# A change to a kernel

A Trainium2 kernel in raw Bass. Each change is traced through the code before it is run; then its result is given, and at the end why.

## The inputs

From the reference program:

~~~python
kernel_name = 'mk_seq_preln_d1_jaxref_r4_292138'
_drawn_inputs = setup_inputs
def setup_inputs(seed: int=0):
    np.random.seed(seed)
    _w = jnp.asarray
    def _L0_attn_setup():
        import jax, jax.numpy as jnp
        import numpy as np
        DIM = 256
        N_HEADS = 16
        HEAD_DIM = DIM // N_HEADS
        D_LATENT = 64
        B, T = (1, 1024)
        key = jax.random.key(seed)
        ks = jax.random.split(key, 6)
        s = 0.02
        return {'x': jax.random.normal(ks[0], (B, T, DIM), dtype=jnp.float32), 'W_DKV': jax.random.normal(ks[1], (DIM, D_LATENT), dtype=jnp.float32) * s, 'W_UK': jax.random.normal(ks[2], (D_LATENT, DIM), dtype=jnp.float32) * s, 'W_UV': jax.random.normal(ks[3], (D_LATENT, DIM), dtype=jnp.float32) * s, 'W_UQ': jax.random.normal(ks[4], (DIM, DIM), dtype=jnp.float32) * s, 'W_O': jax.random.normal(ks[5], (DIM, DIM), dtype=jnp.float32) * s}
    _L0_attn_in = _L0_attn_setup()
    def _L0_ffn_setup():
        import jax, jax.numpy as jnp
        import numpy as np
        D_MODEL = 256
        D_FF = 512
        NUM_EXPERTS = 8
        TOP_K = 2
        BATCH, SEQ = (2, 512)
        key = jax.random.key(seed)
        ks = jax.random.split(key, 5)
        s = 0.02
        x = jax.random.normal(ks[0], (BATCH, SEQ, D_MODEL), jnp.float32)
        Wr = jax.random.normal(ks[1], (D_MODEL, NUM_EXPERTS), jnp.float32) * s
        temp = jnp.ones((1,), jnp.float32)
        W1 = jax.random.normal(ks[2], (NUM_EXPERTS, D_MODEL, 2 * D_FF), jnp.float32) * s
        b1 = jnp.zeros((NUM_EXPERTS, 2 * D_FF), jnp.float32)
        W2 = jax.random.normal(ks[3], (NUM_EXPERTS, D_FF, D_MODEL), jnp.float32) * s
        b2 = jnp.zeros((NUM_EXPERTS, D_MODEL), jnp.float32)
        return {'x': x, 'Wr': Wr, 'temp': temp, 'W1': W1, 'b1': b1, 'W2': W2, 'b2': b2}
    _L0_ffn_in = _L0_ffn_setup()
    _d = {'L0_attn_x': _L0_attn_in['x'], 'L0_attn_W_DKV': _L0_attn_in['W_DKV'], 'L0_attn_W_UK': _L0_attn_in['W_UK'], 'L0_attn_W_UV': _L0_attn_in['W_UV'], 'L0_attn_W_UQ': _L0_attn_in['W_UQ'], 'L0_attn_W_O': _L0_attn_in['W_O'], 'L0_ffn_Wr': _L0_ffn_in['Wr'], 'L0_ffn_temp': _L0_ffn_in['temp'], 'L0_ffn_W1': _L0_ffn_in['W1'], 'L0_ffn_b1': _L0_ffn_in['b1'], 'L0_ffn_W2': _L0_ffn_in['W2'], 'L0_ffn_b2': _L0_ffn_in['b2']}
    _x0 = _d['L0_attn_x']
    _d['L0_attn_x'] = jax.random.normal(jax.random.fold_in(jax.random.key(seed), 1), (4, 1024, 256), dtype=_x0.dtype)
    del _x0
    return _d
def setup_inputs(seed=0):
    import zlib
    import numpy as np
    out = dict(_drawn_inputs(seed))
    spreads = {'L0_ffn_b1': (0.0, 0.8), 'L0_ffn_b2': (0.0, 0.8)}
    factors = {'L0_attn_W_DKV': 8.0,
     'L0_attn_W_UK': 8.0,
     'L0_attn_W_UV': 8.0,
     'L0_attn_W_UQ': 8.0,
     'L0_attn_W_O': 8.0,
     'L0_ffn_W1': 3.029,
     'L0_ffn_W2': 3.007}
    for name, (base, spread) in spreads.items():
        noise = np.random.default_rng([zlib.crc32(name.encode()), seed]).standard_normal(out[name].shape)
        drawn = base * np.exp(spread * noise) if base else spread * noise
        out[name] = jnp.asarray(drawn.astype(out[name].dtype))
    for name, factor in factors.items():
        out[name] = (out[name] * factor).astype(out[name].dtype)
    return out
~~~

## The kernel

This version passes the check below. Parts that the changes do not touch are left out, as marked.

~~~python
from contextlib import ExitStack
import concourse.bass as bass
from concourse import mybir
F32 = mybir.dt.float32
F32R = mybir.dt.float32r
BF16 = mybir.dt.bfloat16
I32 = mybir.dt.int32
ALU = mybir.AluOpType
ACT = mybir.ActivationFunctionType
AX = mybir.AxisListType
P = 128
BATCH, SEQ, D = 4, 1024, 256
NTOK = BATCH * SEQ
DC = D // P
LAT = 64
HEADS, HD = 16, 16
QUAD = 4
NQUAD = BATCH * HEADS // QUAD
CHUNK = 512
NCHUNK = NTOK // CHUNK
TPC = CHUNK // P
QT = SEQ // P
EPS = 1e-5
SCALE = HD ** -0.5
EXPERTS, TOP, FF = 8, 2, 512
FC = FF // P
PARTS = 2
ROW_TILE = 64
STACK = 3 * HD
# ... lines 30 to 33 left out
HALF = 512
PER_HALF = HALF // P
UNITS = QT + PER_HALF
PROB_BLOCKS = [(0, 0), (1, 0), (2, 0), (3, 0), (0, 1), (1, 1), (2, 1), (3, 1), (4, 1), (5, 1), (6, 1), (7, 1)]
MAX_BLOCKS = [(1, 0), (2, 0), (3, 0), (4, 0), (0, 0), (5, 0), (4, 1), (6, 0), (5, 1), (6, 1), (7, 0), (7, 1)]
# ... lines 39 to 41 left out
    j, half = PROB_BLOCKS[u]
    first = max(0, j * P - half * HALF)
    return j, half, first, HALF - first, j >= half * PER_HALF
def max_unit(u):
    i, half = MAX_BLOCKS[u]
# ... lines 47 to 59 left out
RING = 4
NM, NS = 3, 3
NP = 16
LEAD = UNITS + 4
LAG = 2
TURN = 2
TOTAL = NQUAD * UNITS
PER_QUAD = UNITS * QUAD
# ... lines 68 to 74 stand in the diff
GROUP_END = [max(k for k, group in enumerate(GROUP_OF) if group == n) for n in range(9)]
# ... lines 76 to 86 stand in the diff
def at_chunk(step, first, count):
# ... lines 88 to 100 stand in the diff
        if at_chunk(step, 0, CHUNK_STEPS):
# ... lines 102 to 104 left out
        if at_route(step, ADD_AT, 2 * PAIRS) and at_route(step, ADD_AT, 2 * PAIRS)[1] % 2 == 0:
            b, k = at_route(step, ADD_AT, 2 * PAIRS)
            groups.append((step, ("add", b, k // 2)))
        if at_route(step, NORMAL_AT, PAIRS):
# ... lines 109 to 116 stand in the diff
SLOT_TILES = (TOP * NTOK + EXPERTS * (P - 1)) // P
# ... lines 118 to 123 left out
OUT_ROWS = NTOK + P
def fused_phase(nc, dram, x, w_dkv, w_uk, w_uv, w_uq, w_o, w_r, temp, w1, w2, out, arena, tables_of):
    BIG = 3.0e38
# ... lines 127 to 129 left out
    for step in range(TOTAL + TURN + 1):
# ... lines 131 to 135 left out
    aux_at = {group: k for k, (_, group) in enumerate(aux_groups())}
    with ExitStack() as ctx:
        def sb(name, shape, dt=F32):
            return ctx.enter_context(nc.sbuf_tensor(name, shape, dt))
        def ps(name, shape, dt=F32):
            return ctx.enter_context(nc.psum_tensor(name, shape, dt))
        def sem(name):
            return ctx.enter_context(nc.semaphore(name))
        def several(make, n, name, *rest):
            return [make(f"{name}{p}", *rest) for p in range(n)]
        q_st = [stacks[:, w, :, :] for w in range(RING)]
# ... lines 147 to 150 left out
        ident = sb("b_ident", [P, P])
# ... lines 152 to 156 left out
        max_rows = several(sb, 2, "b_max_rows", [PARTS * HT, P])
        ctx_out = several(sb, 2, "b_ctx_out", [P, SEQ])
# ... lines 159 to 173 left out
        part = several(sb, 2, "a_part", [P, PARTS, CHUNK], F32R)
        v_out = several(sb, 2, "a_v", [P, 2, D])
        wo = sb("c_wo", [P, DC, D])
        wr = sb("c_wr", [P, DC, EXPERTS])
        temp_in = sb("c_temp", [P, 1])
        inv_temp = sb("c_inv_temp", [P, 1])
        den_in = sb("c_den_in", [P, P])
        inv_den = sb("c_inv_den", [P, P])
        spread = sb("c_spread", [P, DC, SEQ])
# ... lines 183 to 191 left out
        first_row = sb("c_first_row", [P, BT, ROW])
        second_row = sb("c_second_row", [P, BT, ROW])
# ... lines 194 to 197 left out
        order = sb("r_order", tokens)
        logits = sb("r_logits", tokens)
        rank = sb("r_rank", tokens)
        second = sb("r_second", tokens)
        one_hot = several(sb, 2, "r_one_hot", tokens)
        picked = sb("r_picked", tokens)
        top = several(sb, 2, "r_top", [P, BT])
        key = sb("r_key", [P, BT])
        gap = sb("r_gap", [P, BT])
        power = sb("r_power", [P, BT])
        total = sb("r_total", [P, BT])
        slot_f = sb("r_slot_f", [P, BT])
        slot = several(sb, 2, "r_slot", [P, TOP, BT], I32)
# ... lines 211 to 216 stand in the diff
        scan_ones = sb("r_scan_ones", [P, EXPERTS * BT])
        running = sb("r_running", [P, EXPERTS, BT])
        at_slot = sb("r_at_slot", [P, EXPERTS, BT])
        count = sb("r_count", [P, EXPERTS])
        start = sb("r_start", [P, EXPERTS])
        base = sb("r_base", [P, EXPERTS])
        region = sb("r_region", [P, EXPERTS])
# ... lines 224 to 234 left out
        max_ps = several(ps, NM, "b_max_ps", [P, HALF])
        prob_ps = several(ps, NS, "b_prob_ps", [P, HALF])
# ... lines 237 to 248 stand in the diff
        zeroed = sem("a_zeroed")
# ... lines 250 to 278 left out
        aux_ps_ok = sem("x_aux_ps_ok")
        aux_copied = sem("x_aux_copied")
# ... lines 281 to 291 left out
        rows_ok = sem("b_rows_ok")
        rows_in = several(sem, RING, "b_rows_in")
# ... lines 294 to 298 left out
        ctx_st = several(sem, 2, "b_ctx_st")
        small_in = sem("c_small_in")
# ... lines 301 to 303 left out
        inv_den_ok = sem("c_inv_den_ok")
        inv_st = sem("c_inv_st")
        spread_in = sem("c_spread_in")
# ... lines 307 to 313 left out
        xn2_ok = sem("c_xn2_ok")
        copy_ok = sem("c_copy_ok")
        gap_ok = sem("r_gap_ok")
        power_ok = sem("r_power_ok")
        chosen_ok = sem("r_chosen_ok")
        route_chain = sem("r_route_chain")
        slot_ok = sem("r_slot_ok")
# ... lines 321 to 326 stand in the diff
        late_stats_ok = sem("l_stats_ok")
# ... lines 328 to 339 left out
        def _(sp):
# ... lines 341 to 365 left out
            def load_stack(g):
                b, w = divmod(g, RING)
                if g >= RING:
                    sp.wait_ge(prob_sc_ok, PER_QUAD * (g - RING + 1))
                c, first = divmod(w * QUAD, P // HD)
                if b == 0:
                    sp.wait_ge(start_part_st[c], 16 * 4)
                elif w == 0:
                    for p in range(2):
                        sp.wait_ge(part_st[p], 16 * 2 * DC * b)
                for stack, parts, runs in ((q_st[w], dram["q_parts"], Q_RUNS), (k_st[w], dram["k_parts"], K_RUNS)):
                    rows = parts[c].rearrange("g (r j s) n -> s (g r) j n", r=HD, s=2)
                    for s in range(2):
                        for to, start, n in runs:
                            to += s * ROW_TILE
                            sp.dma_start(stack[to:to + n * HD, :, :].bitcast(F32),
                                         rows[s][start:start + n * HD, first // 2:first // 2 + QUAD // 2,
                                                 b * SEQ:(b + 1) * SEQ]).then_inc(stack_ok[w], 16)
            def load_v(g):
# ... lines 385 to 390 left out
                if g:
# ... lines 392 to 418 stand in the diff
            def spread_den(b):
                sp.wait_ge(inv_den_ok, b + 1)
                if b:
                    sp.wait_ge(heads_ok, 2 * DC * b)
                sp.dma_start(dram["inv"][b * HEADS:(b + 1) * HEADS, :].rearrange("h (t n) -> (h t) n", n=P),
                             inv_den[:]).then_inc(inv_st, 16)
                sp.wait_ge(inv_st, 16 * (b + 1))
                for c in range(DC):
                    first = b * HEADS + c * (P // HD)
                    sp.dma_start(spread[:, c, :], dram["inv"][first:first + P // HD, :].unsqueeze(1).to_broadcast(
                        [P // HD, HD, SEQ])).then_inc(spread_in, 16)
            def load_x2(b):
                if b:
                    sp.wait_ge(xn2_ok, BT * b)
                    sp.wait_ge(x2_st, 16 * b)
                sp.dma_start(x2[:], x[b * SEQ:(b + 1) * SEQ, :].rearrange("(t p) d -> p t d", p=P)).then_inc(
                    x2_in, 16)
# ... lines 436 to 459 left out
            for n in range(4):
# ... lines 461 to 469 stand in the diff
                for j in range(2 * DC):
# ... lines 471 to 474 left out
                if s == UNITS:
                    sp.wait_ge(pad_row_ok, 1)
                    sp.dma_start(out[NTOK:OUT_ROWS, :], pad_row[:, 0:D]).then_inc(spare_st, 16)
# ... lines 478 to 488 stand in the diff
                g, u = divmod(s - LEAD - LAG - UNITS - 1, UNITS)
                if u == 0 and 0 <= g < NQUAD:
                    store_ctx(g)
# ... lines 492 to 507 stand in the diff
                sp.dma_start(w2_sb[:, e, :, :], w2[e].rearrange("(f p) n -> p f n", p=P)).then_inc(w_in[e], 16)
            sp.wait_ge(late_x2_ok, PAIRS)
            sp.dma_start(out[LATE * SEQ:BATCH * SEQ, :].rearrange("(t p) d -> p t d", p=P), x2[:]).then_inc(x2_st, 16)
# ... lines 511 to 517 left out
        def _(pool):
# ... lines 519 to 589 left out
            def second_weights(b):
                pool.wait_ge(slot_ok, TOP * b + 1)
                if b:
                    pool.wait_ge(second_in_slot, 16 * BT * b)
                nc.gpsimd.tensor_copy(second_row[:, :, ROW_W], second_weight[b % 2][:]).then_inc(second_ok, 1)
                nc.gpsimd.tensor_copy(second_row[:, :, ROW_ID].bitcast(I32), token_id[b % 2][:]).then_inc(second_ok, 1)
            def scatter(b, n):
                k, t = divmod(n, BT)
                row, done = (first_row, first_in_slot) if k == 0 else (second_row, second_in_slot)
                if n == 0:
                    pool.wait_ge(xn2_ok, BT * (b + 1))
# ... lines 601 to 615 stand in the diff
                    nc.gpsimd.tensor_copy(
                        wuq_rh[:, d, m * P:(m + 1) * P].rearrange("p (r h) -> p r h", r=HD),
                        wuq[:, d, m * P:(m + 1) * P].rearrange("p (h r) -> p r h", r=HD)).then_inc(w_order_ok, 1)
# ... lines 619 to 622 left out
            for c in range(2):
                tiles_of = slice(c * TPC, (c + 1) * TPC)
# ... lines 625 to 631 stand in the diff
                    pool.wait_ge(var_ok, chunk - 1)
# ... lines 633 to 638 left out
                for t in range(PAIRS):
                    if at_route(s, ADD_AT + 2 * t + 2):
                        residual(at_route(s, ADD_AT + 2 * t + 2)[0], t)
                if at_route(s, NORMAL_AT - 2):
# ... lines 643 to 652 stand in the diff
                unit = s - LEAD
# ... lines 654 to 663 left out
        def _(dve):
            done = {norm_chain: 0, norm2_chain: 0, route_chain: 0}
            def then(ins, on):
                done[on] += 1
                ins.then_inc(on, 1)
                dve.wait_ge(on, done[on])
            def wide(ap, n=EXPERTS):
                return ap.unsqueeze(2).to_broadcast([P, ap.shape[1], n])
# ... lines 672 to 712 left out
            def invert(b):
                dve.wait_ge(den_in_ok, 16 * (b + 1))
                if b:
                    dve.wait_ge(inv_st, 16 * b)
                nc.vector.reciprocal(inv_den[:], den_in[:]).then_inc(inv_den_ok, 1)
# ... lines 718 to 749 left out
            def start_rest(n):
                dve.wait_ge(start_hi_ok, n + 1)
                nc.vector.tensor_tensor(start_part[n][:, 1, :].bitcast(F32R), start_ps[(6 + n) % 8][:],
                                        start_part[n][:, 0, :], ALU.subtract).then_inc(start_lo_ok, 1)
            def late_heads(k):
# ... lines 755 to 764 stand in the diff
                dve.wait_ge(late_proj_ok, t + 1)
# ... lines 766 to 783 left out
            def batch_norm(b):
# ... lines 785 to 832 stand in the diff
                    nc.vector.tensor_copy(slot[b % 2][:, k, :], slot_f[:]).then_inc(slot_ok, 1)
# ... lines 834 to 868 left out
            nc.vector.tensor_copy(start_ckvT[:, CHUNK:2 * CHUNK], start_ps[5][0:LAT, :]).then_inc(start_ckvT_ok[1], 1)
# ... lines 870 to 878 stand in the diff
                    combine(NQUAD - 1, s - TOTAL)
                if at_chunk(s, -7, 1):
                    chunk_norm(at_chunk(s, -7, 1)[0])
                if at_chunk(s, -3, 2):
# ... lines 883 to 890 stand in the diff
                if at_route(s, NORMAL_AT - 3):
                    batch_norm(at_route(s, NORMAL_AT - 3)[0])
                if at_route(s, NORMAL_AT - 1, 2):
# ... lines 894 to 906 stand in the diff
            for t in range(PAIRS):
# ... lines 908 to 910 left out
            for t in range(BT):
# ... lines 912 to 921 stand in the diff
# ... lines 922 to 945 left out
            def normal_copied(b, t):
                act.wait_ge(aux_ps_ok, aux_at["normal", b, t] + 1)
# ... lines 948 to 962 stand in the diff
                act.wait_ge(rows_ps_ok, g + 1)
# ... lines 964 to 969 stand in the diff
# ... lines 970 to 973 left out
            def aux_copies(s):
                if at_chunk(s, 0, CHUNK_STEPS) and at_chunk(s, 0, CHUNK_STEPS)[1] in GROUP_END:
                    project_copied(*at_chunk(s, 0, CHUNK_STEPS))
                if at_route(s, ADD_AT, 2 * PAIRS) and at_route(s, ADD_AT, 2 * PAIRS)[1] % 2:
                    b, k = at_route(s, ADD_AT, 2 * PAIRS)
# ... lines 979 to 984 stand in the diff
# ... lines 985 to 996 left out
            def late_turned(t):
                act.wait_ge(late_xT_ps_ok, t + 1)
                nc.scalar.activation(normalT[:, 2 * t:2 * t + 2, :, :].rearrange("p t c n -> p (t c n)"),
                                     late_ps[t][:], ACT.Copy).then_inc(late_xnT_ok[0], 1)
            act.dma_start(wuq, w_uq.rearrange("(c p) n -> p c n", p=P)).then_inc(w_order_in, 16)
# ... lines 1002 to 1007 stand in the diff
            nc.scalar.activation(start_ckvT[:, 0:CHUNK], start_ps[4][0:LAT, :], ACT.Copy).then_inc(start_ckvT_ok[0], 1)
# ... lines 1009 to 1012 left out
# ... lines 1013 to 1027 stand in the diff
                    if q == 2:
# ... lines 1029 to 1037 stand in the diff
                if place[item] < NM:
# ... lines 1039 to 1152 left out
            def counts(b):
                pe.wait_ge(aux_copied, aux_at["count", b])
                pe.wait_ge(chosen_ok, b + 1)
# ... lines 1156 to 1161 stand in the diff
                if at_route(s, ADD_AT, 2 * PAIRS):
                    heads_added(*at_route(s, ADD_AT, 2 * PAIRS))
                if at_route(s, NORMAL_AT, PAIRS):
# ... lines 1165 to 1172 stand in the diff
                    for t in range(TPC):
# ... lines 1174 to 1197 left out
            def start_values(n):
                pe.wait_ge(start_lo_ok, n + 1)
                for i in range(2):
                    t = 2 * n + i
# ... lines 1202 to 1207 stand in the diff
                    for c in range(DC):
# ... lines 1209 to 1231 left out
            for n in range(4):
# ... lines 1233 to 1240 stand in the diff
                for q in range(QUAD):
                    n = s * QUAD + q
                    if s < TOTAL:
# ... lines 1244 to 1253 stand in the diff
                late_normal(t)
# ... lines 1255 to 1259 left out
def expert_phase(nc, dram, arena, b_dram, tables_of, out):
    with ExitStack() as ctx:
        def sb(name, shape, dt=F32):
            return ctx.enter_context(nc.sbuf_tensor(name, shape, dt))
        def ps(name, shape, dt=F32):
            return ctx.enter_context(nc.psum_tensor(name, shape, dt))
        def sem(name):
            return ctx.enter_context(nc.semaphore(name))
        U, B = SLOT_UNROLL, ROW_BUFS
# ... lines 1269 to 1272 left out
        ident = sb("e_ident", [P, P])
# ... lines 1274 to 1286 left out
        rows_ok = [sem(f"e_rows_ok{n}") for n in range(B)]
# ... lines 1288 to 1322 left out
        def _(sp):
            for e in range(EXPERTS):
# ... lines 1325 to 1330 stand in the diff
                sp.sem_inc(w_ready, 1)
# ... lines 1332 to 1466 left out
def build(nc, x, w_dkv, w_uk, w_uv, w_uq, w_o, w_r, temp, w1, b1, w2, b2, out):
    dram = {
        "q_parts": nc.dram_tensor("q_parts", [DC, PARTS, P, NTOK], F32).ap(),
# ... lines 1470 to 1506 left out
~~~

## The check

Each version is built for the chip and then run in the instruction-level simulator with its race detector on. The run must end, and the outputs must be finite and agree with the reference within bounds. A version can fail by a data race, a semaphore race, a deadlock, NaN or inf, wrong values, a read of memory that it has not written, or a refusal by the build. The simulator fills memory that was never written with NaN and refuses most reads of bytes that still belong to an earlier tile.

## Change 1, to the kernel above

~~~diff
--- before.py
+++ after.py
@@ -68,7 +68,8 @@
 PERIOD = PER_QUAD
 COMBINE_STEPS = 3
 HT = QUAD * QT
-CHUNK_AT = [7, 19]
+CHUNK_AT = [7, 20]
+FIRST_CHUNK_AT = [17, 29]
 CHUNK_STEPS = 12
 GROUP_OF = [0, 1, 2, 2, 3, 3, 4, 4, 5, 6, 7, 8]
 TURN_GROUPS, LATENT_GROUP, QK_GROUP, V_GROUP = DC, 2, 3, 7
@@ -76,11 +77,13 @@
 SPLIT_AT = [6, 8, 9, 10]
 BT = SEQ // P
 PAIRS = BT // 2
-HEADS_AT, ADD_AT, NORMAL_AT = 27, 32, 44
-ROUTER_AT, COUNT_AT, SCATTER_AT = 48, 52, 55
+LOAD_AT, INVERT_AT, SPREAD_AT, HEADS_AT, ADD_AT, NORMAL_AT = 20, 23, 24, 28, 32, 44
+ROUTER_AT, CHOOSE_AT, COUNT_AT, SCATTER_AT = 48, 50, 67, 75
+CHOOSE_STEPS, FIND_STEPS = 9, 6
 LATE = BATCH - 1
 LAST = BATCH * PERIOD + 24
 START_PARTS = 3
+START_BUSY = 4
 def turned_at(step):
     g, u = divmod(step - TURN, UNITS)
     return g - 1 if u == 0 and 1 <= g <= NQUAD else None
@@ -88,13 +91,19 @@
     period, slot = divmod(step - first, PERIOD)
     if 0 <= period and period + 1 < BATCH:
         for i in range(2):
-            k = slot - CHUNK_AT[i]
+            k = slot - (CHUNK_AT if period else FIRST_CHUNK_AT)[i]
             if 0 <= k < count:
                 return 2 * (period + 1) + i, k
     return None
 def at_route(step, first, count=1):
     batch, k = divmod(step - first - PERIOD, PERIOD)
     return (batch, k) if 0 <= batch < LATE and k < count else None
+def at_count(step, first, count=1):
+    batch, k = divmod(step - first - PERIOD, PERIOD)
+    if 0 <= batch < LATE - 1 and k < count:
+        return batch, k
+    k = step - first + COUNT_AT - CHOOSE_AT - CHOOSE_STEPS - PERIOD * LATE
+    return (LATE - 1, k) if 0 <= k < count else None
 def aux_groups():
     groups = []
     for step in range(LAST):
@@ -109,8 +118,8 @@
             groups.append((step, ("normal", *at_route(step, NORMAL_AT, PAIRS))))
         if at_route(step, ROUTER_AT):
             groups.append((step, ("router", at_route(step, ROUTER_AT)[0])))
-        if at_route(step, COUNT_AT):
-            groups.append((step, ("count", at_route(step, COUNT_AT)[0])))
+        if at_count(step, COUNT_AT):
+            groups.append((step, ("count", at_count(step, COUNT_AT)[0])))
     return groups + [(LAST, ("router", LATE)), (LAST, ("count", LATE))]
 REGION = NTOK + P
 ROW_W, ROW_ID, ROW = D, D + 1, D + 2
@@ -211,6 +220,7 @@
         token_f = sb("r_token_f", [P, BT])
         token_id = several(sb, 2, "r_token_id", [P, BT], I32)
         second_weight = several(sb, 2, "r_second_weight", [P, BT])
+        counted = sb("r_counted", [P, 2 * EXPERTS * BT])
         chosen = sb("r_chosen", [P, EXPERTS, BT], BF16)
         before = sb("r_before", [P, P], BF16)
         ones = sb("r_ones", [P, P], BF16)
@@ -237,12 +247,14 @@
         acc_ps = ps("b_acc_ps", [P, HALF])
         aux_ps = ps("x_aux_ps", [P, HALF])
         start_ps = max_ps + prob_ps + [acc_ps, aux_ps]
-        late_ps = max_ps + prob_ps[0:1]
+        late_spread_ps = max_ps + prob_ps[0:1]
+        late_ps = prob_ps[1:3] + max_ps[0:2]
+        spread_to = spread[:].rearrange("p c (t n) -> p c t n", n=P)
         logit_ps = aux_ps[:, 0:EXPERTS * BT].rearrange("p (t e) -> p t e", t=BT)
         prefix_flat = aux_ps[:, 0:EXPERTS * BT]
         total_flat = aux_ps[:, EXPERTS * BT:2 * EXPERTS * BT]
-        prefix_ps = prefix_flat.rearrange("p (e t) -> p e t", t=BT)
-        total_ps = total_flat.rearrange("p (e t) -> p e t", t=BT)
+        prefix = counted[:, 0:EXPERTS * BT].rearrange("p (e t) -> p e t", t=BT)
+        per_tile = counted[:, EXPERTS * BT:2 * EXPERTS * BT]
         w_order_in = sem("a_w_order_in")
         w_project_in = sem("a_w_project_in")
         w_order_ok = sem("a_w_order_ok")
@@ -321,6 +333,10 @@
         first_in_slot = sem("r_first_in_slot")
         second_in_slot = sem("r_second_in_slot")
         second_ok = sem("r_second_ok")
+        den_st = sem("c_den_st")
+        late_zero_ok = sem("l_zero_ok")
+        late_const_ok = sem("l_const_ok")
+        late_spread_ok = sem("l_spread_ok")
         late_heads_ok = sem("l_heads_ok")
         late_proj_ok = sem("l_proj_ok")
         late_x2_ok = sem("l_x2_ok")
@@ -392,27 +408,19 @@
                     sp.wait_ge(v_aug_ok, g)
                 sp.dma_start(v_in[:], dram["v"].rearrange("(b t p) d -> b p t d", b=BATCH, p=P)[
                     b, :, :, w * QUAD * HD:(w + 1) * QUAD * HD]).then_inc(v_in_ok, 16)
-            def load_max_rows(g):
-                w = g % RING
-                sp.wait_ge(rows_ok, g + 1)
-                for n in range(PARTS):
-                    for s in range(2):
-                        to = s * ROW_TILE + STACK + n
-                        of = n * HT + s * HT // 2
-                        sp.dma_start(q_st[w][to:to + 1, :, :].bitcast(F32).rearrange("o j (t n) -> o (j t) n", n=P),
-                                     max_rows[g % 2][of:of + HT // 2, :]).then_inc(rows_in[w], 16)
             def store_ctx(g):
                 sp.wait_ge(acc_out[1], g + 1)
                 sp.dma_start(dram["den"][g * QUAD:(g + 1) * QUAD, :],
-                             ctx_out[g % 2][1:P:2 * HD, :]).then_inc(ctx_st[g % 2], 16)
+                             ctx_out[g % 2][1:P:2 * HD, :]).then_inc(den_st, 16)
                 sp.dma_start(dram["ctx"][g], ctx_out[g % 2][:]).then_inc(ctx_st[g % 2], 16)
             def load_heads(b):
-                for p in range(2):
-                    sp.wait_ge(ctx_st[p], 32 * RING // 2 * (b + 1))
+                sp.wait_ge(den_st, 16 * RING * (b + 1))
                 sp.dma_start(den_in[:], dram["den"][b * HEADS:(b + 1) * HEADS, :].rearrange(
                     "h (t n) -> (h t) n", n=P)).then_inc(den_in_ok, 16)
                 if b:
                     sp.wait_ge(aux_ps_ok, aux_at["router", b - 1] + 1)
+                for p in range(2):
+                    sp.wait_ge(ctx_st[p], 16 * RING // 2 * (b + 1))
                 context = dram["ctx"].rearrange("g (q s) n -> s (g q) n", s=2)[0]
                 sp.dma_start(heads[:], context[b * D:(b + 1) * D, :].rearrange("(c p) n -> p c n", p=P)).then_inc(
                     heads_in, 16)
@@ -461,9 +469,6 @@
                 store_start_v(n)
             load_x(2)
             load_v(0)
-            sp.dma_start(wo[:], w_o.rearrange("(c p) n -> p c n", p=P)).then_inc(small_in, 16)
-            sp.dma_start(wr[:], w_r.rearrange("(c p) n -> p c n", p=P)).then_inc(small_in, 16)
-            sp.dma_start(temp_in[:], temp.rearrange("(o n) -> o n", o=1).to_broadcast([P, 1])).then_inc(small_in, 16)
             for s in range(LAST):
                 if at_chunk(s, -12, 1) and at_chunk(s, -12, 1)[0] > 2:
                     load_x(at_chunk(s, -12, 1)[0])
@@ -478,11 +483,9 @@
                     for n in range(SPARE):
                         first = EXPERTS * REGION + n * P
                         sp.dma_start(dram["rows"][first:first + P, :], pad_row[:]).then_inc(spare_st, 16)
-                if turned_at(s - 1) is not None:
-                    load_max_rows(turned_at(s - 1))
-                g, u = divmod(s + UNITS, UNITS)
-                if u == 0 and 0 < g < NQUAD:
-                    load_stack(g)
+                for g in range(1, NQUAD):
+                    if s == g * UNITS - (5 if g == RING else UNITS):
+                        load_stack(g)
                 g, u = divmod(s + 3, UNITS)
                 if u == 0 and 0 < g < NQUAD:
                     load_v(g)
@@ -492,16 +495,17 @@
                 g, u = divmod(s - LEAD - LAG - UNITS - 1, UNITS)
                 if u == 0 and NQUAD - RING <= g < NQUAD - 1:
                     free_stack(g)
-                if at_route(s, HEADS_AT - 6):
-                    load_heads(at_route(s, HEADS_AT - 6)[0])
-                if at_route(s, HEADS_AT - 2):
-                    spread_den(at_route(s, HEADS_AT - 2)[0])
-                    load_x2(at_route(s, HEADS_AT - 2)[0])
+                if at_route(s, LOAD_AT):
+                    load_heads(at_route(s, LOAD_AT)[0])
+                if at_route(s, SPREAD_AT):
+                    spread_den(at_route(s, SPREAD_AT)[0])
+                if at_route(s, LOAD_AT + 2):
+                    load_x2(at_route(s, LOAD_AT + 2)[0])
                 if at_route(s, ADD_AT + 12):
                     store_x2(at_route(s, ADD_AT + 12)[0])
-            load_x2(LATE)
+                if s == LATE * PERIOD + PERIOD + 2:
+                    load_x2(LATE)
             load_heads(LATE)
-            spread_den(LATE)
             free_stack(NQUAD - 1)
             sp.wait_ge(pv_ok, TOTAL)
             for e in range(EXPERTS):
@@ -601,15 +605,25 @@
                 elif t == 0:
                     pool.wait_ge(slot_ok, TOP * (b + 1))
                     pool.wait_ge(second_ok, 2 * (b + 1))
-                    pool.wait_ge(copy_ok, 2 * (b + 1))
+                    pool.wait_ge(copy_ok, PAIRS * (b + 1))
                 to = bass.IndirectOffsetOnAxis(ap=slot[b % 2][:, k, t:t + 1], axis=0)
                 nc.gpsimd.indirect_dma_start(out=dram["rows"], out_offset=to, in_=row[:, t, :],
                                              in_offset=None).then_inc(done, 16)
+            def late_constant():
+                per_chunk = P // HD
+                nc.gpsimd.memset(spread[:], 0.0).then_inc(late_zero_ok, 1)
+                pool.wait_ge(late_zero_ok, 1)
+                nc.gpsimd.affine_select(out=spread_to.rearrange("p c t (h r) -> p c t h r", r=HD),
+                                        in_=spread_to.rearrange("p c t (h r) -> p c t h r", r=HD),
+                                        compare_op=ALU.not_equal, fill=1.0, base=0,
+                                        pattern=[[-BT * per_chunk, DC], [-1, BT], [-BT, per_chunk], [0, HD]],
+                                        channel_multiplier=1).then_inc(late_const_ok, 1)
             nc.gpsimd.memset(ident[:], 0.0).then_inc(zeroed, 1)
             nc.gpsimd.memset(minus_half[:], -0.5).then_inc(zeroed, 1)
             pool.wait_ge(zeroed, 2)
             nc.gpsimd.affine_select(out=ident[:], in_=ident[:], compare_op=ALU.not_equal, fill=1.0, base=0,
                                     pattern=[[-1, P]], channel_multiplier=1).then_inc(ident_ok, 1)
+            constants()
             pool.wait_ge(w_order_in, 32)
             for d in range(DC):
                 for m in range(DC):
@@ -625,7 +639,6 @@
                 pool.wait_ge(start_var_ok, c + 1)
                 inverse_root(c, mean_var2[:, tiles_of, 1], var_eps2[:, tiles_of], rstd2[:, tiles_of],
                              newton2[:, tiles_of], start_chain, start_rstd_ok)
-            constants()
             for s in range(LAST):
                 if at_chunk(s, -6, 1):
                     chunk = at_chunk(s, -6, 1)[0]
@@ -643,10 +656,12 @@
                     b = at_route(s, NORMAL_AT - 2)[0]
                     pool.wait_ge(var2_ok, b + 1)
                     inverse_root(b, mean_var2[:, :, 1], var_eps2[:], rstd2[:], newton2[:], rstd2_chain, rstd2_ok)
-                if at_route(s, SCATTER_AT - 1):
-                    second_weights(at_route(s, SCATTER_AT - 1)[0])
-                if at_route(s, SCATTER_AT, TOP * BT):
-                    scatter(*at_route(s, SCATTER_AT, TOP * BT))
+                if at_count(s, SCATTER_AT - 1):
+                    second_weights(at_count(s, SCATTER_AT - 1)[0])
+                if at_count(s, SCATTER_AT, TOP * BT):
+                    scatter(*at_count(s, SCATTER_AT, TOP * BT))
+                if s == LATE * PERIOD + HEADS_AT + 2 * DC + 4:
+                    late_constant()
                 g, u = divmod(s - PER_HALF * 2, UNITS)
                 if u == 0 and 0 <= g < NQUAD:
                     v_copy(g)
@@ -755,10 +770,9 @@
                 half, c = divmod(k, DC)
                 if k == 0:
                     dve.wait_ge(heads_in, 16 * BATCH)
-                    dve.wait_ge(spread_in, 16 * DC * BATCH)
+                dve.wait_ge(late_spread_ok, k + 1)
                 tile = heads[:, c, half * CHUNK:(half + 1) * CHUNK]
-                nc.vector.tensor_tensor(tile, tile, spread[:, c, half * CHUNK:(half + 1) * CHUNK],
-                                        ALU.mult).then_inc(late_heads_ok, 1)
+                nc.vector.tensor_tensor(tile, tile, late_spread_ps[k][:], ALU.mult).then_inc(late_heads_ok, 1)
             def late_residual(t):
                 if t == 0:
                     dve.wait_ge(x2_in, 16 * BATCH)
@@ -785,48 +799,66 @@
                 for t in range(BT):
                     last = nc.vector.bn_aggr(mean_var2[:, t, :], stats2[:, t, :])
                 last.then_inc(var2_ok, 1)
-            def best(k, values):
-                then(nc.vector.tensor_reduce(top[k][:], values[:], AX.X, ALU.max), route_chain)
-                then(nc.vector.tensor_tensor(rank[:], values[:], wide(top[k][:]), ALU.is_equal), route_chain)
-                then(nc.vector.tensor_tensor(rank[:], rank[:], order[:], ALU.mult), route_chain)
-                then(nc.vector.tensor_reduce(key[:], rank[:], AX.X, ALU.max), route_chain)
-                then(nc.vector.tensor_tensor(one_hot[k][:], order[:], wide(key[:]), ALU.is_equal), route_chain)
-            def choose_first(b):
-                dve.wait_ge(aux_ps_ok, aux_at["router", b] + 1)
-                nc.vector.tensor_scalar(logits[:], logit_ps, inv_temp[:, 0:1], None, ALU.mult).then_inc(aux_copied, 1)
-                dve.wait_ge(aux_copied, aux_at["router", b] + 1)
-                best(0, logits)
-            def choose_second(b):
-                then(nc.vector.tensor_scalar(second[:], one_hot[0][:], -BIG, BIG / 2, ALU.mult, ALU.add), route_chain)
-                then(nc.vector.tensor_tensor(second[:], second[:], logits[:], ALU.min), route_chain)
-                best(1, second)
-                nc.vector.tensor_tensor(chosen[:].rearrange("p e t -> p t e"), one_hot[0][:], one_hot[1][:],
-                                        ALU.add).then_inc(chosen_ok, 1)
-                nc.vector.tensor_tensor(gap[:], top[1][:], top[0][:], ALU.subtract).then_inc(gap_ok, 1)
-                then(nc.vector.tensor_tensor(base[:], region[:], start[:], ALU.add), route_chain)
-            def weigh(b):
-                dve.wait_ge(power_ok, b + 1)
-                then(nc.vector.tensor_scalar(total[:], power[:], 1.0, None, ALU.add), route_chain)
-                then(nc.vector.reciprocal(total[:], total[:]), route_chain)
-                nc.vector.tensor_copy(first_row[:, :, ROW_W], total[:])
-                nc.vector.tensor_copy(first_row[:, :, ROW_ID].bitcast(I32), token_f[:])
-                nc.vector.tensor_tensor(second_weight[b % 2][:], power[:], total[:], ALU.mult)
-                nc.vector.tensor_copy(token_id[b % 2][:], token_f[:])
-                then(nc.vector.tensor_scalar(token_f[:], token_f[:], float(SEQ), None, ALU.add), route_chain)
-            def find_slots(b):
-                index = aux_at["count", b]
-                dve.wait_ge(aux_ps_ok, index + 1)
-                then(nc.vector.tensor_tensor_scan(running[:].rearrange("p e t -> p (e t)"), scan_ones[:],
-                                                  total_flat, 0.0, ALU.mult, ALU.add), route_chain)
-                then(nc.vector.tensor_tensor(at_slot[:], running[:], total_ps, ALU.subtract), route_chain)
-                then(nc.vector.tensor_tensor(count[:], running[:, :, BT - 1], at_slot[:, :, 0], ALU.subtract),
-                     route_chain)
-                then(nc.vector.tensor_tensor(base[:], base[:], at_slot[:, :, 0], ALU.subtract), route_chain)
-                then(nc.vector.tensor_tensor(at_slot[:], at_slot[:], wide(base[:], BT), ALU.add), route_chain)
-                nc.vector.tensor_tensor(at_slot[:], at_slot[:], prefix_ps, ALU.add).then_inc(aux_copied, 1)
-                dve.wait_ge(aux_copied, index + 1)
-                then(nc.vector.tensor_tensor(start[:], start[:], count[:], ALU.add), route_chain)
-                for k in range(TOP):
+            def best(k, values, part):
+                if part == 0:
+                    then(nc.vector.tensor_reduce(top[k][:], values[:], AX.X, ALU.max), route_chain)
+                    then(nc.vector.tensor_tensor(rank[:], values[:], wide(top[k][:]), ALU.is_equal), route_chain)
+                else:
+                    then(nc.vector.tensor_tensor(rank[:], rank[:], order[:], ALU.mult), route_chain)
+                    then(nc.vector.tensor_reduce(key[:], rank[:], AX.X, ALU.max), route_chain)
+                    then(nc.vector.tensor_tensor(one_hot[k][:], order[:], wide(key[:]), ALU.is_equal), route_chain)
+            def choose(b, part):
+                if part == 0:
+                    dve.wait_ge(aux_ps_ok, aux_at["router", b] + 1)
+                    nc.vector.tensor_scalar(logits[:], logit_ps, inv_temp[:, 0:1], None, ALU.mult).then_inc(
+                        aux_copied, 1)
+                    dve.wait_ge(aux_copied, aux_at["router", b] + 1)
+                elif part == 1:
+                    best(0, logits, 0)
+                elif part == 2:
+                    best(0, logits, 1)
+                elif part == 3:
+                    then(nc.vector.tensor_scalar(second[:], one_hot[0][:], -BIG, BIG / 2, ALU.mult, ALU.add),
+                         route_chain)
+                    then(nc.vector.tensor_tensor(second[:], second[:], logits[:], ALU.min), route_chain)
+                elif part == 4:
+                    best(1, second, 0)
+                elif part == 5:
+                    best(1, second, 1)
+                elif part == 6:
+                    nc.vector.tensor_tensor(chosen[:].rearrange("p e t -> p t e"), one_hot[0][:], one_hot[1][:],
+                                            ALU.add).then_inc(chosen_ok, 1)
+                    nc.vector.tensor_tensor(gap[:], top[1][:], top[0][:], ALU.subtract).then_inc(gap_ok, 1)
+                    then(nc.vector.tensor_tensor(base[:], region[:], start[:], ALU.add), route_chain)
+                elif part == 7:
+                    dve.wait_ge(power_ok, b + 1)
+                    then(nc.vector.tensor_scalar(total[:], power[:], 1.0, None, ALU.add), route_chain)
+                    then(nc.vector.reciprocal(total[:], total[:]), route_chain)
+                else:
+                    nc.vector.tensor_copy(first_row[:, :, ROW_W], total[:])
+                    nc.vector.tensor_copy(first_row[:, :, ROW_ID].bitcast(I32), token_f[:])
+                    nc.vector.tensor_tensor(second_weight[b % 2][:], power[:], total[:], ALU.mult)
+                    nc.vector.tensor_copy(token_id[b % 2][:], token_f[:])
+                    then(nc.vector.tensor_scalar(token_f[:], token_f[:], float(SEQ), None, ALU.add), route_chain)
+            def find_slots(b, part):
+                if part == 0:
+                    dve.wait_ge(aux_copied, aux_at["count", b] + 1)
+                    then(nc.vector.tensor_tensor_scan(running[:].rearrange("p e t -> p (e t)"), scan_ones[:],
+                                                      per_tile, 0.0, ALU.mult, ALU.add), route_chain)
+                    then(nc.vector.tensor_tensor(at_slot[:].rearrange("p e t -> p (e t)"),
+                                                 running[:].rearrange("p e t -> p (e t)"), per_tile,
+                                                 ALU.subtract), route_chain)
+                elif part == 1:
+                    then(nc.vector.tensor_tensor(count[:], running[:, :, BT - 1], at_slot[:, :, 0], ALU.subtract),
+                         route_chain)
+                    then(nc.vector.tensor_tensor(base[:], base[:], at_slot[:, :, 0], ALU.subtract), route_chain)
+                elif part == 2:
+                    then(nc.vector.tensor_tensor(at_slot[:], at_slot[:], wide(base[:], BT), ALU.add), route_chain)
+                    then(nc.vector.tensor_tensor(at_slot[:], at_slot[:], prefix, ALU.add), route_chain)
+                elif part == 3:
+                    then(nc.vector.tensor_tensor(start[:], start[:], count[:], ALU.add), route_chain)
+                else:
+                    k = part - 4
                     then(nc.vector.tensor_tensor(picked[:], one_hot[k][:], at_slot[:].rearrange("p e t -> p t e"),
                                                  ALU.mult), route_chain)
                     then(nc.vector.tensor_reduce(slot_f[:], picked[:], AX.X, ALU.add), route_chain)
@@ -870,9 +902,10 @@
             for n in range(8):
                 start_rest(n)
             dve.wait_ge(const_ok, ROUTE_CONSTS)
-            dve.wait_ge(small_in, 48)
-            then(nc.vector.reciprocal(inv_temp[:], temp_in[:]), route_chain)
             for s in range(LAST):
+                if s == PERIOD:
+                    dve.wait_ge(small_in, 48)
+                    then(nc.vector.reciprocal(inv_temp[:], temp_in[:]), route_chain)
                 if s < TOTAL:
                     maxima(s)
                 elif s < TOTAL + COMBINE_STEPS:
@@ -883,8 +916,8 @@
                     chunk, k = at_chunk(s, -3, 2)
                     normalise(chunk, 2 * k)
                     normalise(chunk, 2 * k + 1)
-                if at_route(s, HEADS_AT - 3):
-                    invert(at_route(s, HEADS_AT - 3)[0])
+                if at_route(s, INVERT_AT):
+                    invert(at_route(s, INVERT_AT)[0])
                 for t in range(PAIRS):
                     if at_route(s, ADD_AT + 2 * t + 3):
                         statistics(at_route(s, ADD_AT + 2 * t + 3)[0], t)
@@ -894,13 +927,10 @@
                     b, k = at_route(s, NORMAL_AT - 1, 2)
                     for t in range(k * PAIRS, (k + 1) * PAIRS):
                         normalise2(b, t)
-                if at_route(s, ROUTER_AT + 2):
-                    choose_first(at_route(s, ROUTER_AT + 2)[0])
-                if at_route(s, ROUTER_AT + 3):
-                    choose_second(at_route(s, ROUTER_AT + 3)[0])
-                if at_route(s, COUNT_AT + 1):
-                    weigh(at_route(s, COUNT_AT + 1)[0])
-                    find_slots(at_route(s, COUNT_AT + 1)[0])
+                if at_route(s, CHOOSE_AT, CHOOSE_STEPS):
+                    choose(*at_route(s, CHOOSE_AT, CHOOSE_STEPS))
+                if at_count(s, COUNT_AT + 1, FIND_STEPS):
+                    find_slots(*at_count(s, COUNT_AT + 1, FIND_STEPS))
             invert(LATE)
             for k in range(2 * DC):
                 late_heads(k)
@@ -912,10 +942,10 @@
                 normalise2(LATE, t)
             late_turned(1)
             late_turned(3)
-            choose_first(LATE)
-            choose_second(LATE)
-            weigh(LATE)
-            find_slots(LATE)
+            for part in range(CHOOSE_STEPS):
+                choose(LATE, part)
+            for part in range(FIND_STEPS):
+                find_slots(LATE, part)
             tables()
         @block.scalar
         def _(act):
@@ -948,15 +978,17 @@
                 nc.scalar.activation(normalT[:, 2 * t:2 * t + 2, :, :].rearrange("p t c n -> p (t c n)"), aux_ps[:],
                                      ACT.Copy).then_inc(aux_copied, 1)
             def second_copy(b, k):
-                act.wait_ge(xn2_ok, BT * (b + 1))
-                if b:
-                    act.wait_ge(second_in_slot, 16 * BT * b)
-                half = slice(k * PAIRS, (k + 1) * PAIRS)
-                nc.scalar.activation(second_row[:, half, 0:D], first_row[:, half, 0:D], ACT.Copy).then_inc(copy_ok, 1)
+                if k == 0:
+                    act.wait_ge(xn2_ok, BT * (b + 1))
+                    if b:
+                        act.wait_ge(second_in_slot, 16 * BT * b)
+                pair = slice(2 * k, 2 * k + 2)
+                nc.scalar.activation(second_row[:, pair, 0:D], first_row[:, pair, 0:D], ACT.Copy).then_inc(copy_ok, 1)
             def acc_copy(g, half):
                 act.wait_ge(pv_ok, g * UNITS + HALF_DONE[half])
                 if g >= 2 and half == 0:
-                    act.wait_ge(ctx_st[g % 2], 32 * (g // 2))
+                    act.wait_ge(ctx_st[g % 2], 16 * (g // 2))
+                    act.wait_ge(den_st, 16 * (g - 1))
                 nc.scalar.activation(ctx_out[g % 2][:, half * HALF:(half + 1) * HALF], acc_ps[:],
                                      ACT.Copy).then_inc(acc_out[half], 1)
             def rows_copy(g):
@@ -964,6 +996,18 @@
                 if g >= 2:
                     act.wait_ge(rows_in[(g - 2) % RING], 32 * PARTS * ((g - 2) // RING + 1))
                 nc.scalar.activation(max_rows[g % 2][:], turned_ps(g)[0:PARTS * HT, :], ACT.Copy).then_inc(rows_ok, 1)
+            def load_max_rows(g):
+                w = g % RING
+                act.wait_ge(rows_ok, g + 1)
+                for n in range(PARTS):
+                    for s in range(2):
+                        to = s * ROW_TILE + STACK + n
+                        of = n * HT + s * HT // 2
+                        act.dma_start(q_st[w][to:to + 1, :, :].bitcast(F32).rearrange("o j (t n) -> o (j t) n", n=P),
+                                      max_rows[g % 2][of:of + HT // 2, :]).then_inc(rows_in[w], 16)
+            def count_copied(b):
+                act.wait_ge(aux_ps_ok, aux_at["count", b] + 1)
+                nc.scalar.activation(counted[:], aux_ps[:, 0:2 * EXPERTS * BT], ACT.Copy).then_inc(aux_copied, 1)
             def exponential(n):
                 width = prob_unit(prob_at(n)[0] % UNITS)[3]
                 act.wait_ge(prob_sc_ok, n + 1)
@@ -979,6 +1023,8 @@
                     proj_copied(b, k // 2)
                 if at_route(s, NORMAL_AT, PAIRS):
                     normal_copied(*at_route(s, NORMAL_AT, PAIRS))
+                if at_count(s, COUNT_AT):
+                    count_copied(at_count(s, COUNT_AT)[0])
             def power_of(b):
                 act.wait_ge(gap_ok, b + 1)
                 nc.scalar.activation(power[:], gap[:], ACT.Exp).then_inc(power_ok, 1)
@@ -1002,6 +1048,9 @@
             act.dma_start(wuk, w_uk).then_inc(w_order_in, 16)
             act.dma_start(wdkv[:], w_dkv.rearrange("(c p) n -> p c n", p=P)).then_inc(w_project_in, 16)
             act.dma_start(wuv[:], w_uv).then_inc(w_project_in, 16)
+            act.dma_start(wo[:], w_o.rearrange("(c p) n -> p c n", p=P)).then_inc(small_in, 16)
+            act.dma_start(wr[:], w_r.rearrange("(c p) n -> p c n", p=P)).then_inc(small_in, 16)
+            act.dma_start(temp_in[:], temp.rearrange("(o n) -> o n", o=1).to_broadcast([P, 1])).then_inc(small_in, 16)
             for c in range(2):
                 start_turned(c)
             act.wait_ge(start_ckv_ps_ok, 1)
@@ -1013,15 +1062,16 @@
             for s in range(LAST):
                 if turned_at(s) is not None:
                     rows_copy(turned_at(s))
+                    load_max_rows(turned_at(s))
                 g, u = divmod(s - LEAD, UNITS)
                 if u == LAG and 0 < g <= NQUAD:
                     acc_copy(g - 1, 1)
                 if u == HALF_DONE[0] + LAG and 0 <= g < NQUAD:
                     acc_copy(g, 0)
-                if at_route(s, COUNT_AT):
-                    power_of(at_route(s, COUNT_AT)[0])
-                if at_route(s, NORMAL_AT + 5, 2):
-                    second_copy(*at_route(s, NORMAL_AT + 5, 2))
+                if at_route(s, CHOOSE_AT + 6):
+                    power_of(at_route(s, CHOOSE_AT + 6)[0])
+                if at_route(s, NORMAL_AT + 5, PAIRS):
+                    second_copy(*at_route(s, NORMAL_AT + 5, PAIRS))
                 for q in range(QUAD):
                     if 0 <= s - LEAD < TOTAL:
                         exponential((s - LEAD) * QUAD + q)
@@ -1029,9 +1079,10 @@
                         aux_copies(s)
             late_turned(0)
             late_turned(2)
-            for k in range(2):
+            for k in range(PAIRS):
                 second_copy(LATE, k)
             power_of(LATE)
+            count_copied(LATE)
         @block.tensor
         def _(pe):
             def bank_free(item):
@@ -1156,6 +1207,8 @@
                 flat = chosen[:].rearrange("p e t -> p (e t)")
                 nc.tensor.matmul(prefix_flat, before[:], flat, start=True, stop=True)
                 nc.tensor.matmul(total_flat, ones[:], flat, start=True, stop=True).then_inc(aux_ps_ok, 1)
+            def keep_busy():
+                nc.tensor.matmul(aux_ps[:], ident[:], wo[:].rearrange("p c n -> p (c n)"), start=True, stop=True)
             def aux(s):
                 if at_chunk(s, 0, CHUNK_STEPS):
                     project(*at_chunk(s, 0, CHUNK_STEPS))
@@ -1165,8 +1218,10 @@
                     normal_turned(*at_route(s, NORMAL_AT, PAIRS))
                 if at_route(s, ROUTER_AT, 2):
                     router(*at_route(s, ROUTER_AT, 2))
-                if at_route(s, COUNT_AT):
-                    counts(at_route(s, COUNT_AT)[0])
+                if at_count(s, COUNT_AT):
+                    counts(at_count(s, COUNT_AT)[0])
+                if s < LEAD:
+                    keep_busy()
             def start_turn(c):
                 pe.wait_ge(start_xn_ok, c + 1)
                 for d in range(DC):
@@ -1202,6 +1257,15 @@
                     last = nc.tensor.matmul(start_ps[(6 + n) % 8][:, i * D:(i + 1) * D],
                                             start_ckvT[:, t * P:(t + 1) * P], wuv[:], start=True, stop=True)
                 last.then_inc(start_v_ps_ok, 1)
+            def late_spread(k):
+                half, c = divmod(k, DC)
+                if k == 0:
+                    pe.wait_ge(inv_den_ok, BATCH)
+                    pe.wait_ge(late_const_ok, 1)
+                for t in range(TPC):
+                    last = nc.tensor.matmul(late_spread_ps[k][:, t * P:(t + 1) * P],
+                                            spread_to[:, c, half * TPC + t, :], inv_den[:], start=True, stop=True)
+                last.then_inc(late_spread_ok, 1)
             def late_add(t):
                 pe.wait_ge(late_heads_ok, (2 * t * P // CHUNK + 1) * DC)
                 for i in range(2):
@@ -1233,8 +1297,10 @@
                 start_values(n)
             pe.wait_ge(start_lo_ok, 8)
             pe.wait_ge(start_v_ok, 4)
+            pe.wait_ge(small_in, 48)
+            for n in range(START_BUSY):
+                keep_busy()
             pe.wait_ge(const_ok, ROUTE_CONSTS)
-            pe.wait_ge(small_in, 48)
             for s in range(LAST):
                 if turned_at(s) is not None:
                     max_rows_transposed(turned_at(s))
@@ -1244,10 +1310,11 @@
                         max_scores(n)
                     if 0 <= s - LEAD < TOTAL:
                         prob_scores(n - LEAD * QUAD)
-                    if q == 1:
-                        aux(s)
+                aux(s)
                 if 0 <= s - LEAD - LAG < TOTAL:
                     products(s - LEAD - LAG)
+            for k in range(2 * DC):
+                late_spread(k)
             for t in range(PAIRS):
                 late_add(t)
             for t in range(PAIRS):
@@ -1325,6 +1392,8 @@
                 for n in range(2):
                     sp.dma_start(bias[n][:, e, :], b_dram[n][e:e + 1, :].to_broadcast(
                         [P, b_dram[n].shape[1]])).then_inc(bias_in[e], 16)
+                if e == 0:
+                    sp.wait_ge(rows_ok[0], 16)
             for e in range(EXPERTS):
                 sp.wait_ge(w_in[e], 32)
                 sp.wait_ge(bias_in[e], 32)
~~~

### Trace

1. The diff, in its order.
- Constants: `CHUNK_AT` 7/20, new `FIRST_CHUNK_AT` 17/29, routing slots moved, `at_count` added; `LAST` is unchanged.
- PSUM names: `late_spread_ps`, `late_ps` on partly other banks, `counted` in SBUF.
- Semaphores: `den_st`, `late_zero_ok`, `late_const_ok`, `late_spread_ok`.
- SP: `load_max_rows` leaves, `den` and `ctx` stores get separate semaphores, `load_stack(4)` and the routing loads move.
- Pool: `late_constant` on `spread`; scatter scheduled by `at_count`.
- DVE: routing cut into parts; `find_slots` reads `counted`.
- ACT: `load_max_rows`, `count_copied`, second copy in four pairs, weight loads.
- PE: `keep_busy`, `late_spread`, `aux` after the q loop.
- Expert phase: one SP wait on `rows_ok[0]`.

2. Base numbers: UNITS = 8 + 4 = 12, PERIOD = 48, LEAD = 16, TOTAL = 192, LAST = 4*48 + 24 = 216, LATE = 3, BT = 8, PAIRS = 4, so TOP*BT = 16.

3. Aux bank order. Does a group fall between the router and its DVE copy? For b = 0 the router is at steps 96 and 97 and `choose` part 0 at 98. Chunks use slots 7..18 and 20..31 (17..28 and 29..40 in period 0), adds 32..39, normals 44..47. Slots 0..2 hold only the router. Count is at 48 + 67 + 48b = 115, slot 19, exactly the gap between the two chunks. `count_copied` runs on ACT in the same step and increments `aux_copied` once; the old DVE increment is gone. The order of ACT's copies matches `aux_groups`. This closes.

4. `keep_busy` writes `aux_ps` without a semaphore at s < 16, and four times before the loop. Its operands `ident` and `wo` are ready through `pe.wait_ge(small_in, 48)` and the earlier start work. `start_ps[7]` is `aux_ps`; its readers are covered by `start_lo_ok` 8 and `start_v_ok` 4. The first projection is at 17, on PE, with the first copy after it. `turned_ps` is left out; turn steps such as 14 + 48 fall among projections, and no turn group stands in `aux_groups`, which points to other banks.

5. `load_max_rows` on ACT: does writing rows 48, 49, 112 and 113 of `q_st[w]` overtake the readers of quad g-4? `act.wait_ge(rows_ok, g + 1)` follows `rows_ps_ok`, raised on PE after step 12g+14, while probabilities of g-4 end at step 12g-21. The Trainium skill's TensorE page states that matmuls complete in program order, so those reads are over. `max_rows[g % 2]` is protected by `rows_in[(g - 2) % RING]`, 64 per use. Closed.

6. `den_st`. `acc_copy(g, 0)` waits `ctx_st[g % 2]` at 16*(g//2) and `den_st` at 16*(g-1). For g = 2 it waits for 16. Stores `den` 0 and `den` 1 both increment this one semaphore. `store_ctx(1)` is issued at SP step 43, waiting only for `acc_out[1]` at 2; the ACT wait stands at step 46. Nothing printed makes `den` 0 finish before `den` 1 is issued. The Trainium skill's DMA page says that completion is not FIFO per issuing engine and that two transfers in flight on one semaphore can meet a wait early. So 16 can be reached by a mix, a possible semaphore race, dependent on timing. Held open for the ranking.

7. Late spread. `pattern` gives 1 where p = 64c + t + 8h, matching `inv_den` rows (head*8 + t). `late_spread` waits `inv_den_ok` 4 and `late_const_ok`. `late_ps[2]` is `max_ps[0]`, read by `late_heads(0)`; `late_add(2)` waits `late_heads_ok` 4. `spread` is reset at step 180, after heads of b = 2 at 172..175; which engine reads it there is left out.

8. Loads. `load_stack(4)` now at 43; chunk 3 runs 29..40. The lines that place its part stores are left out, but the last split index is 10, step 39. `load_x2(LATE)` at 194 follows `store_x2(2)` at 188. Nothing found.

9. `at_count` for the last batch inside the loop, b = LATE - 1 = 2. `k = step - first + 67 - 50 - 9 - 144 = step - first - 136`. Count: first = 67, step 203, just after `choose` for b = 2 at 194..202. `find_slots`: first = 68, steps 204..209. `second_weights`: first = 74, step 210. `scatter`: first = 75, steps 211..226 for k = 0..15.

10. Does the Pool loop reach 226? It is `for s in range(LAST)`, ending at 215. Only k = 0..4 are issued: five first-choice rows groups of b = 2. The remaining eleven, with all eight of the second choice (k = 8..15), have no step. Before the change they ran at 55 + 48 + 96 = 199..214, inside the loop, so the old schedule needed no remainder and the diff adds none.

11. Who waits for them? After the loop ACT runs `second_copy(LATE, k)`, whose k = 0 does `act.wait_ge(second_in_slot, 16 * BT * b)` = 16*8*3 = 384. Batches 0 and 1 (steps 171..186 for b = 1) give 2*8*16 = 256. Batch 2 gives none. More could come only from the second half of `scatter(LATE, ...)`, which at t == 0 does `pool.wait_ge(copy_ok, PAIRS * (b + 1))` = 16; `copy_ok` stands at 12 until `second_copy(LATE)` runs. `second_weights(LATE)` itself also waits `second_in_slot` at 384. ACT waits on Pool's scatters and Pool waits on ACT or on scatters that were never issued.

12. Expert phase: the SP wait on `rows_ok[0]` depends on gather lines left out; it lies after the stall anyway.

13. Weighing. Step 6 depends on two stores overlapping and on how the detector treats one queue. Steps 9 to 11 hold on every schedule: 256 against a wait of 384 that nothing can raise. The forecast is a hang at the end of the fused phase, with a semaphore race on `den_st` as the second possibility.

Verdict before the run: it deadlocks (chance of passing: 5 in 100).

### Result

The version failed with a semaphore race.

~~~text
SemaphoreRace: Activation (I-4178) waits for semaphore $200 c_den_st >= 16, which can be met by SP (I-156) (incremented it to 16) and also by SP (I-186) (incremented it to 32): on hardware the wait may pass after either.
~~~

## Trying a fix

Step 6 found this race: I-156 and I-186 are the `den` stores of quads 0 and 1, and I-4178 is `acc_copy(2, 0)`. Each `den` store must await its predecessor. Steps 9 to 11 name another fault, eleven unissued scatters, which is mended too.

~~~diff
--- before.py
+++ after.py
@@ -411,4 +411,6 @@
             def store_ctx(g):
                 sp.wait_ge(acc_out[1], g + 1)
+                if g:
+                    sp.wait_ge(den_st, 16 * g)
                 sp.dma_start(dram["den"][g * QUAD:(g + 1) * QUAD, :],
                              ctx_out[g % 2][1:P:2 * HD, :]).then_inc(den_st, 16)
@@ -661,4 +663,7 @@
                 if at_count(s, SCATTER_AT, TOP * BT):
                     scatter(*at_count(s, SCATTER_AT, TOP * BT))
+                if s == LAST - 1:
+                    for n in range(at_count(s, SCATTER_AT, TOP * BT)[1] + 1, TOP * BT):
+                        scatter(LATE - 1, n)
                 if s == LATE * PERIOD + HEADS_AT + 2 * DC + 4:
                     late_constant()
~~~

SP issues store g only after 16*g has arrived, so every later increment of `den_st` follows those counted, with no added semaphore. At step 215 the scatter index is 4, so Pool issues 5 to 15 and `second_in_slot` can reach 384. Their waits rest on earlier work, so no cycle is expected. The risk is a further hidden fault around the reset of `spread`, the late PSUM banks or the wait on `rows_ok[0]`, whose partners are partly left out. Chance of passing: 58 in 100.

The patched version passed the check.

The patched version passed and was not run on a chip. The `den_st` race is cured by real order: SP may no longer have two `den` stores in flight at once. "Each `den` store must await its predecessor" is too strong: one semaphore per `g % 2` would also order the increments. No run tested the scatter hunk alone; it packs scatters 5 to 15 into step 215.

## Why change 1 failed

The case is decided by the rule in the message: a wait must not be reachable through different increments that nothing orders. In the earlier kernel both stores of a quad went to `ctx_st[g % 2]`, with the wait at `32 * (g // 2)`. Store g followed `acc_copy(g, 0)`, which had waited for the stores of quad g-2 on that semaphore.

On a chip (not run) the early pass seems harmless here. `acc_copy` also waits on `ctx_st[g % 2]`, raised by a later 128-partition store, which by the Trainium skill's DMA page uses all 16 engines; each increment is a strongly ordered write landing after that engine's earlier writes, the `den` store's included.

The trace in hindsight. Step 6 quoted the right lines and reached the right arithmetic, then step 13 ranked it below the hang because it "depends on two stores overlapping". The check needs only two increments that nothing orders, either of which can meet the wait. The wait is also met at quad 2, long before the tail.

Step 6 further left out that the neighbouring `ctx_st[g % 2]` wait bears on the chip.

Steps 9 to 11 recount correctly: the loop ends at 215, scatter of batch 2 needs steps 211 to 226, and the wait for 384 in ACT's `second_copy(LATE, k)` stands against 256. The failing run stopped earlier, so this hang was not run. It also rests on the Pool lines after the loop, which are left out and are taken not to issue those scatters. The patched version does not have it: at `s == LAST - 1` Pool issues the scatters that the loop would have missed.

To carry over. When several DMA stores are moved onto one semaphore, check for each wait whether a store beyond those it counts can be issued before the counted ones are known to be complete; if so, the checker can refuse the wait whatever the timing. A wait for all the increments that the semaphore can have received by then, such as the one for 48 on `small_in`, is not such a case. Rank such a fault by where in the program it is first met.
